# A change to a kernel

A Trainium2 kernel in raw Bass. Each change is traced through the code before it is run; then its result is given, and at the end why.

## The inputs

The reference program's inputs, by name, type and shape:

~~~text
L0_attn_x: float32 [8, 512, 128]
L0_attn_Wq: float32 [128, 128]
L0_attn_bq: float32 [128]
L0_attn_Wk: float32 [128, 128]
L0_attn_bk: float32 [128]
L0_attn_Wv: float32 [128, 128]
L0_attn_bv: float32 [128]
L0_attn_Wo: float32 [128, 128]
L0_attn_bo: float32 [128]
L0_ffn_W1: float32 [8, 128, 512]
L0_ffn_b1: float32 [8, 512]
L0_ffn_W2: float32 [8, 512, 128]
L0_ffn_b2: float32 [8, 128]
L0_ffn_Wr: float32 [128, 8]
L0_ffn_br: float32 [8]
L1_attn_Wq: float32 [128, 128]
L1_attn_Wk: float32 [128, 128]
L1_attn_Wv: float32 [128, 128]
L1_attn_Wo: float32 [128, 128]
L1_ffn_router_w: float32 [16, 128]
L1_ffn_router_b: float32 [16]
L1_ffn_w1: float32 [16, 128, 512]
L1_ffn_b1: float32 [16, 512]
L1_ffn_w2: float32 [16, 512, 128]
L1_ffn_b2: float32 [16, 128]
~~~

## The kernel

This version passes the check below. Parts that the changes do not touch are left out, as marked.

~~~python
from contextlib import ExitStack
import concourse.bass as bass
import numpy as np
from concourse import mybir
ALU = mybir.AluOpType
ACT = mybir.ActivationFunctionType
F32 = mybir.dt.float32
BF16 = mybir.dt.bfloat16
I32 = mybir.dt.int32
U32 = mybir.dt.uint32
AX_X = mybir.AxisListType.X
P = 128
D = 128
BATCHES, SEQ = 8, 512
TOKENS = BATCHES * SEQ
NT = TOKENS // P
GT = SEQ // P
NG = NT // GT
# ... lines 19 to 25 left out
E0, S0 = 8, 2
E1, S1 = 16, CAPACITY // P
MAIN, SHORT = 3, S1 - 3
MOE = [dict(E=E0, S=S0, tiles=TOKENS * 2 // (S0 * P) + E0 - 1), dict(E=E1, S=MAIN, tiles=2 * E1)]
assert CAPACITY == S1 * P and NG * E1 == P
PAIRS = 2 * TOKENS
REGION = TOKENS + S0 * P
PADDING = float(2 ** 20)
SPARE = MOE[0]["tiles"] * S0 * P - PAIRS
ROW = D + 1
WROW = FC * P + FC * D + FC + D
FFN0, ATTN, FFN1, LINATTN = range(4)
SUBLAYERS = [FFN0, ATTN, FFN0, FFN1, LINATTN, FFN1]
# ... lines 39 to 44 left out
GROUPS = NG * 4
QK_RING = 4
HI_RING = 3
AHEAD = 2
V_RING = 3
EARLY = 8
LATE = 16
# ... lines 52 to 57 stand in the diff
def constant_layout():
    at, out = 0, {}
    for name, n in [("ident", P), ("before", P), ("ones", P), ("tokid", NT), ("eoff", E1),
                    ("region", E1), ("spare", BLOCKS), ("segrow", NG * E0 + 1), ("segstep", NG * E0),
# ... lines 62 to 66 left out
def constants():
# ... lines 68 to 74 left out
    put("before", p[:, None] < p[None, :])
    put("ones", 1.0)
    put("tokid", np.arange(NT)[None, :] * P + p[:, None])
    put("eoff", np.arange(E1))
    put("region", np.arange(E1) * REGION)
    put("spare", PAIRS + np.arange(BLOCKS)[None, :] * P + p[:, None])
    put("segrow", np.append(np.tile(np.arange(E0) * REGION, NG), E0 * REGION))
    put("segstep", np.tile(np.where(np.arange(E0) < E0 - 1, 1, 1 - E0), NG) * (np.arange(NG * E0) < NG * E0 - 1))
    put("tile", p[:, None])
    put("tilerow", p[:, None] * (S0 * P))
# ... lines 85 to 91 left out
    put("rope_s", np.sin(ang) * np.where(dim < HD // 2, -1.0, 1.0)[:, None])
    return c
WEIGHTS = [("r0", E0), ("rb0", GT * E0), ("wq", D), ("wqr", D), ("wk", D), ("wkr", D), ("wv", D), ("wo", D),
# ... lines 95 to 98 left out
    at, out = 0, {}
# ... lines 100 to 103 left out
def build(nc, x_in, cst_in, w_in, ex0_in, ex1_in, out):
# ... lines 105 to 108 left out
    with ctx:
        def sb(name, shape, dt=F32):
            return ctx.enter_context(nc.sbuf_tensor(name, shape, dt))
        def sem(name):
            return ctx.enter_context(nc.semaphore(name))
        X = sb("X", [P, NT, D])
        CST = sb("CST", [P, CN])
        WT = sb("WT", [P, WN])
        BST = sb("BST", [P, NT, 6])
        LN = sb("LN", [P, 12, NT])
        MEAN, RSTD = LN[:, 0, :], LN[:, 1, :]
        YC = sb("YC", [P, 2, 2, GT, D])
        GATE = sb("GATE", [P, 2, NT])
# ... lines 122 to 126 left out
        def cst(name):
            a, n = CL[name]
            return CST[:, a:a + n]
# ... lines 130 to 132 left out
        ident = cst("ident")
# ... lines 134 to 152 left out
        cv = Carver()
# ... lines 154 to 158 left out
        PL = cv([2, GT, E1])
# ... lines 160 to 162 left out
        BEST = cv([2, NT])
        PICK = cv([2, NT])
        R1 = cv([20, NT])
        SLOT = cv([2, NT], U32)
        SEG = cv([E0 + NG * E0 + 1])
        SW = cv([5, NG * E0 + 1])
        SC = cv([4])
        ET = cv([1], I32)
        TS = cv([1], I32)
        CNT = cv([E0], I32)
        XRB = cv([2, 2, GT, ROW])
        RKB = cv([2, GT * E0])
# ... lines 175 to 181 stand in the diff
        ID = cv([BLOCKS], U32)
        KEY = cv([3, E1])
        LOWER = cv([E1, E1])
        behind = cv.at
        cv = Carver()
        cv.at = shared
# ... lines 188 to 206 left out
        cv = Carver()
        cv.at = behind
# ... lines 209 to 220 left out
        FILL = sb("FILL", [P, S1, ROW])
        ones_bf = sb("ones_bf", [P, P], BF16)
        before_bf = sb("before_bf", [P, P], BF16)
        BUFS = [nc.dram_tensor("dispatched0", (E0 * REGION + SPARE, ROW), F32).ap(),
                nc.dram_tensor("dispatched1", (E1 * REGION, ROW), F32).ap(),
# ... lines 226 to 237 stand in the diff
        s_stats, s_rk = sem("batch_stats_ready"), sem("ranks_copied")
        s_lg, s_lgc = sem("logits_done"), sem("logits_copied")
        s_gap, s_ex = sem("score_gap_ready"), sem("gap_exp_ready")
        s_id = sem("tile_ids_ready")
        s_sum = sem("choices_summed")
        s_mask, s_rank = sem("chosen_ready"), sem("ranks_done")
# ... lines 244 to 250 stand in the diff
        s_y, s_yc = sem("y_done"), sem("y_copied")
        s_yo = [sem(f"y_scattered{r}") for r in range(BLOCKS // S0)]
# ... lines 253 to 260 left out
        s_st1, s_rs1 = sem("front_stats_ready"), sem("front_rstd_ready")
# ... lines 262 to 267 left out
        s_va, s_fill = sem("v_copied"), sem("stack_filled")
# ... lines 269 to 272 left out
        s_m, s_mr = sem("max_scores_done"), sem("max_done")
# ... lines 274 to 289 left out
        def ffn_of(L):
            return sum(k in (FFN0, FFN1) for k in SUBLAYERS[:L])
        FFNS = [k for k in SUBLAYERS if k in (FFN0, FFN1)]
        def moe_of(f):
            return MOE[0 if FFNS[f] == FFN0 else 1]
# ... lines 295 to 304 stand in the diff
            return sum(16 * size(f, tau) for tau in range(r, n, out_ring(f)))
        def out_ring(f):
            return BLOCKS // moe_of(f)["S"]
        def size(f, tau):
            return SHORT if moe_of(f)["E"] == E1 and tau >= E1 else moe_of(f)["S"]
        def late_to(b):
# ... lines 311 to 316 stand in the diff
            return L > 0 and SUBLAYERS[L - 1] == ATTN
        def prepares(L):
            return SUBLAYERS[L] == FFN0 and L + 1 < len(SUBLAYERS) and SUBLAYERS[L + 1] == ATTN
        def combined_within(L):
            return NG - 2 if prepares(L) or carries(L) else 0
        def carries(L):
            return SUBLAYERS[L] == FFN0 and L + 1 < len(SUBLAYERS) and SUBLAYERS[L + 1] == FFN1
        def hidden_route(L):
            return L > 0
        def buffer_of(L):
            return BUFS[0 if SUBLAYERS[L] == FFN0 else sum(k == FFN1 for k in SUBLAYERS[:L + 1])]
        def tiles_to(b):
            return min(MOE[0]["tiles"], ((b + 1) * GT * P * 2 + E0 * (S0 * P - 1)) // (S0 * P))
        def rows0(L):
            return NG * sum(k in (ATTN, LINATTN) for k in SUBLAYERS[:L])
        def start_of(b):
            return tiles_to(b) + 6 if b < NG - 2 else MOE[0]["tiles"] + 1 + 2 * (b - NG + 2)
# ... lines 334 to 353 left out
        def batch(n):
            return 0 <= n < NG
# ... lines 356 to 366 left out
                self.eng.wait_ge(self.s, self.n)
        @block.sync
# ... lines 369 to 375 stand in the diff
                    sp.dma_start(WT[:, 0:ROUTER], w_in[:, 0:ROUTER]).then_inc(s_wr, 16)
            sp.dma_start(WT[:, ROUTER:WN], w_in[:, ROUTER:WN]).then_inc(s_wt, 16)
            sp.dma_start(CST[:, rope:CN], cst_in[:, rope:CN]).then_inc(s_rope_in, 16)
            def clear_experts(buf, e, s_done):
                sp.dma_start(buf[e * REGION:e * REGION + CAPACITY, :].rearrange("(p r) c -> p r c", p=P),
# ... lines 381 to 385 left out
            for a in range(E0 * REGION, E0 * REGION + SPARE, S0 * P):
                sp.dma_start(BUFS[0][a:a + S0 * P, :].rearrange("(p r) c -> p r c", p=P),
                             FILL[:, 0:S0, :]).then_inc(s_cleared, 16)
# ... lines 389 to 408 left out
            def load_stacks(G):
                b, g, r, z = G // 4, G % 4, G % QK_RING, G % HI_RING
                q, k = [QKD[b, w].rearrange("a (d h) t -> (a d) (h t)", h=HEADS) for w in range(2)]
                own = slice(4 * g * SEQ, 4 * (g + 1) * SEQ)
                upper = slice((4 * g + 2) * SEQ, 4 * (g + 1) * SEQ)
# ... lines 414 to 417 left out
                sp.dma_start(QS[0:QK_ROWS, r].rearrange("r h t -> r (h t)"), q[:, own]).then_inc(s_st[r], 16)
                sp.dma_start(KS[0:QK_ROWS, r].rearrange("r h t -> r (h t)"), k[:, own]).then_inc(s_st[r], 16)
                sp.dma_start(QH[HALF:P, z].rearrange("r h t -> r (h t)"), q[0:HALF, upper]).then_inc(s_hi_in[z], 16)
                sp.dma_start(KH[HALF:P, z].rearrange("r h t -> r (h t)"), k[0:HALF, upper]).then_inc(s_hi_in[z], 16)
            def moe(L):
                f = ffn_of(L)
# ... lines 424 to 475 stand in the diff
                    sp.wait_ge(s_fill, 2)
                    sp.wait_ge(s_qd, STORES)
                    load_stacks(0)
                if S == S0:
# ... lines 480 to 486 left out
                if prepares(L):
                    load_stacks(1)
                    load_stacks(2)
            def attention(L):
# ... lines 491 to 501 left out
                for G in range(-1, GROUPS):
                    b, g = G // 4, G % 4
                    if HI_RING <= G + 3 < GROUPS:
# ... lines 505 to 507 left out
                    if 0 <= G + 1 < GROUPS:
# ... lines 509 to 513 left out
            for L, kind in enumerate(SUBLAYERS):
                if kind in (FFN0, FFN1):
# ... lines 516 to 520 left out
        def _(pool):
            nc.gpsimd.memset(FILL[:, :, 0:D], 0.0).then_inc(s_zero, 1)
            chain = Chain(pool, s_pool_chain)
# ... lines 524 to 529 stand in the diff
            def moe(L):
                f = ffn_of(L)
                m, T0 = moe_of(f), TILES0[ffn_of(L)]
                S, tiles = m["S"], m["tiles"]
                if L == 0:
                    for t in range(NT):
# ... lines 536 to 540 left out
                    pool.wait_ge(s_disp, 16 * 2 * NT)
                    pool.memset(QS[64:STACK], 0.0).then_inc(s_fill, 1)
                    pool.memset(KS[64:STACK], 1.0).then_inc(s_fill, 1)
                def scatter(tau):
                    r, at = tau % out_ring(f), tau % out_ring(f) * S
# ... lines 546 to 548 left out
                    for s in range(at, at + size(f, tau)):
                        pool.indirect_dma_start(YK, bass.IndirectOffsetOnAxis(ap=ID[:, s:s + 1], axis=0),
# ... lines 551 to 556 left out
                        pool.wait_ge(s_row, NG * (f + 1) + b + 1)
                        pool.wait_ge(s_slot, NG * (f + 1) + b + 1)
                    send(L + 1, b * GT + j, k)
# ... lines 560 to 565 stand in the diff
                            sent += 1
                if carries(L):
                    for n in range(sent, 2 * NT):
                        send_next(n)
            def linear(L):
                f = ffn_of(L + 1)
                def deviation_of(b, s_in, s_out, n):
                    a = [LN[:, k, b * GT:b * GT + GT] for k in range(12)]
# ... lines 574 to 587 left out
                for i in range(NG + 2):
# ... lines 589 to 591 left out
                        deviation_of(i + 2, s_l1v, s_l1d, i + 3 - FRONTS)
                    if batch(i - 2):
                        dispatch(i - 2, 1)
# ... lines 595 to 604 stand in the diff
                    pool.wait_ge(s_hi, b)
                    pool.tensor_tensor(QR[:, :, :], QF[:, :, :], QP[:, 0], ALU.subtract).then_inc(s_r1, 1)
                    pool.wait_ge(s_mid, b)
# ... lines 608 to 628 stand in the diff
                chain.many(pool.tensor_tensor(a[2], me, mo, ALU.add),
                           pool.tensor_tensor(a[3], me, mo, ALU.subtract),
                           pool.tensor_tensor(a[4], m2e, m2o, ALU.add))
                chain.many(pool.tensor_scalar(a[0], a[2], 0.5, None, ALU.mult),
                           pool.tensor_tensor(a[5], a[3], a[3], ALU.mult))
                chain(pool.tensor_scalar(a[8], a[5], D / 4.0, None, ALU.mult))
                chain(pool.tensor_tensor(a[10], a[8], a[4], ALU.add))
                chain(pool.tensor_scalar(a[6], a[10], 1.0 / D, LN_EPS, ALU.mult, ALU.add))
                chain(pool.tensor_tensor(a[9], a[6], a[7], ALU.pow))
                chain(pool.tensor_tensor(a[10], a[9], a[9], ALU.mult))
                chain(pool.tensor_tensor(a[11], a[10], a[6], ALU.mult))
                chain(pool.tensor_scalar(a[10], a[11], -0.5, 1.5, ALU.mult, ALU.add))
                return pool.tensor_tensor(a[1], a[9], a[10], ALU.mult)
            def route_tags(L, r):
                u, cols = r % 2, slice(r * GT, r * GT + GT)
                if r >= 2:
                    pool.wait_ge(s_batch[u], 16 * 2 * GT * (r // 2))
                for k in range(2):
                    chain(pool.tensor_scalar(XRB[:, u, k, :, D], cst("tokid")[:, cols], float(k * TOKENS), None, ALU.add))
            def route_rows(L, r):
                u, t0 = r % 2, r * GT
                cols = slice(t0, t0 + GT)
                rows = XRB[:, u]
                pool.wait_ge(s_stats, r + 1)
                chain(deviation(cols))
                route_tags(L, r)
                for j in range(GT):
                    ins = pool.tensor_scalar(rows[:, 0, j, 0:D], X[:, t0 + j, :], MEAN[:, t0 + j:t0 + j + 1],
                                             RSTD[:, t0 + j:t0 + j + 1], ALU.subtract, ALU.mult)
# ... lines 658 to 664 stand in the diff
                w = RKB[:, u, :].rearrange("p (a b) -> p a b", a=GT)
                half = PL[:, 0, :, 0:E]
                n = NG * f + r + 1
                m_ = MB[:, u].rearrange("p a b -> p (a b)")[:, 0:GT * E].rearrange("p (a b) -> p a b", a=GT)
                pool.wait_ge(s_mask, n)
                chain(pool.tensor_tensor(half[:, 0:2], m_[:, 0:2], m_[:, 2:4], ALU.add))
                chain(pool.tensor_tensor(SUMF[:, 0:E], half[:, 0], half[:, 1], ALU.add))
                more = pool.tensor_tensor(SUM[:, r + 1, 0:E], SUM[:, r, 0:E], SUMF[:, 0:E], ALU.add)
                if r == NG - 1:
                    more.then_inc(s_sum, 1)
                else:
                    chain(more)
                pool.wait_ge(s_rk, r + 1)
                chain(pool.tensor_tensor(w, w, cst("region")[:, 0:E].unsqueeze(1).to_broadcast((P, GT, E)), ALU.add))
                chain(pool.tensor_tensor(PL[:, :, :, 0:E], OH[:, :, :, 0:E],
                                         w.unsqueeze(1).to_broadcast((P, 2, GT, E)), ALU.mult))
                chain(pool.tensor_tensor(PL[:, :, :, 8:12], PL[:, :, :, 0:4], PL[:, :, :, 4:8], ALU.add))
                chain(pool.tensor_tensor(PL[:, :, :, 12:14], PL[:, :, :, 8:10], PL[:, :, :, 10:12], ALU.add))
                chain(pool.tensor_tensor(R1[:, 9:11, cols].unsqueeze(3), PL[:, :, :, 12:13], PL[:, :, :, 13:14],
                                         ALU.add))
                pool.tensor_copy(SLOT[:, :, cols], R1[:, 9:11, cols]).then_inc(s_slot, 1)
                pool.wait_ge(s_slot, n)
# ... lines 687 to 692 stand in the diff
                if kind in (FFN0, FFN1):
                    moe(L)
# ... lines 695 to 699 left out
        def _(act):
            def front_single(b):
# ... lines 702 to 704 left out
                for j in range(GT):
                    t = b * GT + j
                    ins = act.activation(XS[:, b % 2, j, :], X[:, t, :], ACT.Identity,
                                         bias=LN[:, 8, t:t + 1], scale=RSTD[:, t:t + 1])
                ins.then_inc(s_l1x, 1)
            def scale_rows(b, z):
                act.wait_ge(s_fn, z + b + 1)
                for j in range(GT):
                    t = b * GT + j
                    ins = act.activation(XR[:, 0, t, 0:D], X[:, t, :], ACT.Identity,
                                         bias=LN[:, 8, t:t + 1], scale=RSTD[:, t:t + 1])
# ... lines 716 to 730 left out
            def moe(L):
                f = ffn_of(L)
                m, T0 = moe_of(f), TILES0[ffn_of(L)]
                S, tiles = m["S"], m["tiles"]
                func = ACT.Gelu_apprx_tanh if SUBLAYERS[L] == FFN0 else ACT.Gelu
                if L == 0:
                    route(L)
                if S == S0:
                    act.wait_ge(s_fill0, 1)
                    act.wait_ge(s_tiles, first_kind(f) + 1)
                    for e in range(E0 // 2, E0):
                        end = act.value_load(CNT[0:1, e:e + 1], min_val=e * REGION, max_val=e * REGION + TOKENS)
                        act.dma_start(BUFS[0][bass.ds(end, S0 * P), :].rearrange("(p r) c -> p r c", p=P),
                                      FILL[:, 0:S0, :]).then_inc(s_tails, 16)
                act.wait_ge(s_gap, f + 1)
                act.activation(R1[:, 5, :], R1[:, 4, :], ACT.Exp).then_inc(s_ex, 1)
                def gelus(tau):
                    r, S = tau % RING, size(f, tau)
                    for q in range(FC):
# ... lines 750 to 752 left out
                        act.activation(HT[:, tau % PAIR, q, 0:S * P], hidden_chunk(S, q),
                                       func, bias=WE[:, r, 2 * DFF + q:2 * DFF + q + 1]).then_inc(s_g, 1)
# ... lines 755 to 757 left out
                def first_rows():
                    act.wait_ge(s_d0, 1)
                    for j in range(GT):
                        ins = act.activation(XS[:, 0, j, :], X[:, j, :], ACT.Identity,
                                             bias=LN[:, 8, j:j + 1], scale=RSTD[:, j:j + 1])
# ... lines 763 to 772 left out
                for c in range(0, LAST_STEP + 1 if carries(L) else tiles):
                    if c < tiles:
# ... lines 775 to 778 left out
                    if prepares(L):
# ... lines 780 to 796 left out
                    for b in range(FRONTS):
                        if SUBLAYERS[L] == FFN1 and front_of(b) == c + 3:
                            wait_outputs(act, f, late_to(b))
                            load_outputs(act, L, b)
                    for b in range(2):
                        if SUBLAYERS[L] == FFN1 and L + 1 < len(SUBLAYERS) and front_of(b) + 2 == c:
                            front_single(b)
            def attention(L):
# ... lines 805 to 817 left out
                def ranks(r, n=7):
                    act.wait_ge(s_rank, NG * ffn_of(L + 1) + r + 1)
                    act.activation(RKB[:, r % 2, :], bank(n, 0, GT * E0), ACT.Copy).then_inc(s_rk, 1)
                def last_deviation():
                    cols = slice((NG - 1) * GT, NG * GT)
                    act.wait_ge(s_v7, 1)
                    act.activation(LN[:, 8, cols], LN[:, 6, cols], ACT.Sqrt).then_inc(s_d7, 1)
# ... lines 825 to 847 left out
                def step(G, j):
# ... lines 849 to 881 left out
                for G in range(4 - EARLY, GROUPS + LATE):
                    for j in range(4):
                        step(G, j)
            def linear(L):
                f = ffn_of(L + 1)
                def centre(rows, b, s, s_mid, n):
                    act.wait_ge(s, n)
                    for j in range(GT):
                        t = b * GT + j
                        ins = act.activation(rows[:, j, 0:D], X[:, t, :], ACT.Identity, bias=LN[:, 8, t:t + 1])
# ... lines 892 to 964 left out
            for L, kind in enumerate(SUBLAYERS):
                if kind in (FFN0, FFN1):
# ... lines 967 to 972 left out
            for b in range(NG):
                act.wait_ge(s_comb, NG * (len(FFNS) - 1) + b + 1)
                act.dma_start(res[:, b * GT:b * GT + GT, :], X[:, b * GT:b * GT + GT, :]).then_inc(s_out, 16)
        @block.tensor
        def _(pe):
# ... lines 978 to 989 left out
            def route(L):
                E = E0
# ... lines 992 to 1022 left out
            def moe(L):
                f = ffn_of(L)
                m, T0 = moe_of(f), TILES0[ffn_of(L)]
                E, S, tiles = m["E"], m["S"], m["tiles"]
                if L == 0:
                    route(L)
                if S == S0:
# ... lines 1030 to 1033 left out
                pe.wait_ge(s_slot, NG * (f + 1))
                if E == E1:
                    pe.wait_ge(s_sum1, f - 1)
# ... lines 1037 to 1044 stand in the diff
                        mm = pe.transpose(bank(4, P * s, P * s + P), XP[:, r, s, 0:D], ident)
# ... lines 1046 to 1052 stand in the diff
                            pe.wait_ge(s_g, tau * FC + (T0 * FC + q + 1 - FC))
                        pe.matmul(hidden_chunk(size(f, tau), q), WE[:, r, q * P:q * P + P], XPT[:, tau % PAIR, 0:N],
                                  start=True, stop=True).then_inc(s_h, 1)
                def outputs(tau):
                    r = tau % RING
# ... lines 1058 to 1060 left out
                    for s in range(size(f, tau)):
                        for q in range(FC):
                            mm = pe.matmul(bank(6, P * s, P * s + P), HT[:, tau % PAIR, q, P * s:P * s + P],
                                           WE[:, r, DFF + q * D:DFF + q * D + D], start=(q == 0), stop=(q == FC - 1))
# ... lines 1065 to 1103 left out
                for c in range(1, LAST_STEP + 1 if carries(L) else tiles + 1):
                    if c + 1 < tiles:
# ... lines 1106 to 1109 left out
                    if c < tiles:
# ... lines 1111 to 1116 left out
                    if prepares(L):
# ... lines 1118 to 1127 left out
                    if c <= tiles:
                        outputs(c - 1)
            def attention(L):
# ... lines 1131 to 1152 left out
                def maxima(G, j, w):
                    n = 2 * j + w
                    head, a, r, z = n // GT, n % GT, G % QK_RING, G % HI_RING
                    if 8 * G + n >= 2:
                        pe.wait_ge(s_mr, 8 * G + n - 1)
# ... lines 1158 to 1209 left out
                def step(G, j, read):
# ... lines 1211 to 1217 left out
                    if j == 0 and G == GROUPS:
                        pe.wait_ge(s_mr, 8 * GROUPS)
# ... lines 1220 to 1381 left out
            for L, kind in enumerate(SUBLAYERS):
                if kind in (FFN0, FFN1):
# ... lines 1384 to 1389 left out
        def _(dve):
            chain = Chain(dve, s_dve)
            def group_stats(t0):
                for j in range(GT):
                    ins = dve.bn_stats(BST[:, bass.ds(t0 + j, 1), :].rearrange("p a b -> p (a b)"),
                                       X[:, bass.ds(t0 + j, 1), :].rearrange("p a b -> p (a b)"))
                return ins
            def gather(g, b, k):
                if k == 0:
                    dve.wait_ge(s_yin[b % 2], 32 * (NG // 2 * g + b // 2 + 1))
                for j in range(GT):
                    t = b * GT + j
                    ins = dve.scalar_tensor_tensor(out=X[:, t, :], in0=YC[:, b % 2, k, j, :],
                                                   scalar=GATE[:, k, t:t + 1], in1=X[:, t, :],
# ... lines 1404 to 1409 left out
            def inverse_deviation(b, done=s_fn):
                cols = slice(b * GT, b * GT + GT)
                a = [LN[:, k, cols] for k in range(12)]
# ... lines 1413 to 1422 left out
            def moments(b):
                t0 = b * GT
                chain(group_stats(t0))
                chain.many(*[dve.bn_aggr(LN[:, 0:10:9, t], BST[:, t, :]) for t in range(t0, t0 + GT)])
            def scores_in(b, E, logits, n):
                dve.wait_ge(s_lg, n)
                dve.tensor_tensor(LG[:, :, 0:E], logits.rearrange("p (a b) -> p a b", a=GT),
                                  wt("rb0" if E == E0 else "rb1").rearrange("p (a b) -> p a b", a=GT), ALU.add)\
# ... lines 1431 to 1436 left out
            def chosen_out(b, E, n):
                u, cols = b % 2, slice(b * GT, b * GT + GT)
                oh = OH[:, :, :, 0:E]
                dve.tensor_copy(BEST[:, :, cols].rearrange("p k t -> p t k"), TOP[:, u, :, 0:2]).then_inc(s_dve, 1)
                chain.n += 1
                chain(dve.tensor_copy(PICK[:, :, cols].rearrange("p k t -> p t k"), WHICH[:, u, :, 0:2]))
                for k in range(2):
                    ins = dve.tensor_tensor(oh[:, k], cst("eoff")[:, 0:E].unsqueeze(1).to_broadcast((P, GT, E)),
                                            PICK[:, k, cols].unsqueeze(2).to_broadcast((P, GT, E)), ALU.is_equal)
# ... lines 1446 to 1455 left out
            def place(b, E, ranks, n):
                cols = slice(b * GT, b * GT + GT)
                dve.wait_ge(s_rank, n)
                ins = dve.tensor_tensor(WF[:, :, 0:E], ranks.rearrange("p (a b) -> p a b", a=GT),
                                        cst("region")[:, 0:E].unsqueeze(1).to_broadcast((P, GT, E)), ALU.add)
# ... lines 1461 to 1467 left out
                chain(dve.tensor_reduce(R1[:, 9:11, cols], PL[:, :, :, 0:E], AX_X, ALU.add))
                dve.tensor_copy(SLOT[:, :, cols], R1[:, 9:11, cols]).then_inc(s_slot, 1)
            def ids():
                for k in range(2):
                    dve.tensor_scalar(XR[:, k, :, D], cst("tokid"), float(k * TOKENS), None, ALU.add).then_inc(s_dve, 1)
                    chain.n += 1
                chain(dve.memset(SUM[:, 0], 0.0))
            def normalise(L, i, u, *waits):
                for s, n in waits:
                    dve.wait_ge(s, n)
                for j in range(GT):
                    t = i * (2 * GT) + (GT * u + j)
                    ins = dve.tensor_scalar(XS[:, u, j, :], X[:, bass.ds(t, 1), :].rearrange("p a b -> p (a b)"),
                                            MEAN[:, bass.ds(t, 1)], RSTD[:, bass.ds(t, 1)],
                                            ALU.subtract, ALU.mult)
                ins.then_inc(s_xs, 1)
            def rope(b, n):
                rc, rs = cst("rope_c"), cst("rope_s")
# ... lines 1486 to 1500 left out
                                  wt("bv").rearrange("p (h d) -> p h d", h=HEADS).unsqueeze(1)
                                  .to_broadcast((P, GT, HEADS, HD)), ALU.add).then_inc(s_va, 1)
# ... lines 1503 to 1509 stand in the diff
                dve.wait_ge(s_cst, 16)
                dve.tensor_copy(before_bf[:, :], cst("before"))
                chain(dve.tensor_copy(ones_bf[:, :], cst("ones")))
# ... lines 1513 to 1528 left out
            def moe(L):
                f = ffn_of(L)
                m, T0 = moe_of(f), TILES0[ffn_of(L)]
                E, S, tiles = m["E"], m["S"], m["tiles"]
# ... lines 1533 to 1535 left out
                if E == E0:
# ... lines 1537 to 1541 left out
                    dve.tensor_tensor(CNT[:, :], bank(6, n - E, n), cst("region")[:, 0:E], ALU.add).then_inc(s_dve, 1)
                    chain.n += 1
                    chain(dve.tensor_scalar(SW[:, 0, 0:n], bank(6, 0, n), 1.0 / (S * P),
                                            (S * P - 1.0) / (S * P) - 0.5 + 0.5 / (S * P), ALU.mult, ALU.add))
                    chain(dve.tensor_scalar(SEG[:, E:E + n], SW[:, 0, 0:n], 2.0 ** 23, -2.0 ** 23, ALU.add, ALU.add))
                    chain(dve.tensor_tensor(SW[:, 1, 0:n], SEG[:, E:E + n], SEG[:, 0:n], ALU.subtract))
                    chain(dve.tensor_tensor_scan(SW[:, 2, :], cst("ones")[:, 0:n + 1], SW[:, 1, :], 0.0,
                                                 ALU.mult, ALU.add))
                    dve.tensor_scalar(SW[:, 0, 0:n], SW[:, 2, 0:n], cst("tile"), None, ALU.is_le).then_inc(s_dve, 1)
                    chain.n += 1
                    chain(dve.tensor_tensor(SW[:, 3, :], SEG[:, E:E + n + 1], SW[:, 2, :], ALU.subtract))
                    dve.tensor_tensor(SW[:, 1, 0:n], SW[:, 0, 0:n], cst("segstep"), ALU.mult).then_inc(s_dve, 1)
                    chain.n += 1
                    chain(dve.scalar_tensor_tensor(out=SW[:, 4, :], in0=SW[:, 3, :], scalar=float(S * P),
                                                   in1=cst("segrow"), op0=ALU.mult, op1=ALU.add))
# ... lines 1557 to 1562 left out
                    dve.tensor_copy(ET[:, :], SC[:, 0:1]).then_inc(s_dve, 1)
                    chain.n += 1
                    dve.wait_ge(s_dve, chain.n)
                    dve.tensor_tensor(TS[:, :], SC[:, 2:3], cst("tilerow"), ALU.add).then_inc(s_tiles, 1)
# ... lines 1567 to 1572 left out
                if E == E0:
                    for k in range(2):
                        chain(dve.tensor_scalar(GATE[:, k, :], gates[k], 0.5, None, ALU.mult))
                else:
                    for k in range(2):
                        chain(dve.scalar_tensor_tensor(out=r[14], in0=PICK[:, k, :], scalar=-float(REGION),
# ... lines 1579 to 1587 left out
                def tile_in(tau):
# ... lines 1589 to 1591 left out
                    n_ = size(f, tau) * P
                    dve.tensor_copy(XPT[:, tau % PAIR, 0:n_], bank(4, 0, n_)).then_inc(s_xpc, 1)
                def tile_out(tau):
                    r_, n_, S_ = tau % RING, tau % out_ring(f), size(f, tau)
# ... lines 1596 to 1602 stand in the diff
                                      WE[:, r_, WROW - D:WROW].unsqueeze(1).to_broadcast((P, S_, D)), ALU.add)\
                       .then_inc(s_yc, 1)
                def late_table():
# ... lines 1606 to 1608 left out
                    chain(dve.tensor_scalar(few, bank(5, 0, n), float(MAIN * P), None, ALU.is_le))
                    chain(dve.tensor_reduce(KEY[:, 0, :], few.rearrange("p (b e) -> p e b", e=E), AX_X, ALU.add))
                    chain(dve.scalar_tensor_tensor(out=KEY[:, 1, :], in0=KEY[:, 0, :], scalar=float(E), in1=cst("eoff"),
# ... lines 1612 to 1615 left out
                    chain(dve.tensor_scalar(KEY[:, 2, :], KEY[:, 0, :], cst("tile"), None, ALU.is_equal))
                    chain(dve.tensor_tensor(KEY[:, 0, :], KEY[:, 2, :], cst("eoff"), ALU.mult))
                    chain(dve.tensor_reduce(SC[:, 0:1], KEY[:, 0, :], AX_X, ALU.add))
                    chain(dve.tensor_copy(ET[:, :], SC[:, 0:1]))
                    dve.tensor_scalar(TS[:, :], SC[:, 0:1], float(REGION), float(MAIN * P), ALU.mult, ALU.add)\
# ... lines 1621 to 1635 left out
                for c in range(1, LAST_STEP + 1 if carries(L) else tiles + 1):
                    if c + 1 < tiles:
                        tile_in(c + 1)
                    for b in fronts:
                        if front_of(b) == c:
                            gather(f, b, 0)
                        if front_of(b) == c - 1 and L + 1 < len(SUBLAYERS):
                            moments(b)
                    if prepares(L):
# ... lines 1645 to 1654 left out
                    if c <= tiles:
                        tile_out(c - 1)
                    if prepares(L):
                        for b in early_starting(L, c):
                            gather(f, b, 1)
                            group_stats(b * GT).then_inc(s_st1, 1)
                        if c == FIRST + 1:
                            dve.wait_ge(s_st1, 1)
                            chain.many(*[dve.bn_aggr(LN[:, 0:10:9, t], BST[:, t, :]) for t in range(GT)])
# ... lines 1664 to 1683 left out
                    for b in fronts:
                        if front_of(b) == c:
                            gather(f, b, 1)
                        if front_of(b) == c - 1 and L + 1 < len(SUBLAYERS):
# ... lines 1688 to 1701 left out
                if L == len(SUBLAYERS) - 1:
# ... lines 1703 to 1708 left out
            def attention(L):
                def combine_front(b, k):
                    gather(ffn_of(L - 1), b, k)
                    if k == 1:
                        group_stats(b * GT).then_inc(s_st1, 1)
                def norm_front(b):
                    normalise(L, b // 2, b % 2, (s_rs1, b))
                def maxima(G, j, w):
# ... lines 1717 to 1719 left out
                    dve.tensor_reduce(MX[:, G % 2, head:4:2, a],
                                      PS[:, 1024 * w:1024 * w + 1024].rearrange("p (a b) -> p a b", a=2),
                                      AX_X, ALU.max).then_inc(s_mr, 1)
                def negmax(G):
                    mx = MX[:, G % 2].rearrange("p a b -> p (a b)")
                    dve.wait_ge(s_mr, 8 * G + 8)
# ... lines 1726 to 1742 left out
                def residual(b):
                    dve.wait_ge(s_op, b + 1)
                    xb = X[:, b * GT:b * GT + GT, :]
# ... lines 1746 to 1750 left out
                def last_rows():
                    b, u = NG - 1, (NG - 1) % 2
                    a = [LN[:, k, b * GT:b * GT + GT] for k in range(12)]
# ... lines 1754 to 1776 left out
                def step(G, j):
# ... lines 1778 to 1939 left out
~~~

## The check

Each version is built for the chip and then run in the instruction-level simulator with its race detector on. The run must end, and the outputs must be finite and agree with the reference within bounds. A version can fail by a data race, a semaphore race, a deadlock, NaN or inf, wrong values, a read of memory that it has not written, or a refusal by the build. The simulator fills memory that was never written with NaN and refuses most reads of bytes that still belong to an earlier tile.

## Change 1, to the kernel above

~~~diff
--- before.py
+++ after.py
@@ -52,6 +52,7 @@
 XCHUNKS = NG
 ROUTER = E0 + GT * E0
 RING = 4
+XRING = 8
 PAIR = 2
 BLOCKS = 20
 FRONTS = 4
@@ -175,7 +176,7 @@
         shared = cv.at
         XR = cv([2, NT, ROW])
         WE = cv([RING, WROW])
-        XP = cv([RING, MAIN, ROW])
+        XP = cv([XRING, MAIN, ROW])
         XPT = cv([PAIR, MAIN * P])
         HT = cv([PAIR, FC, MAIN * P])
         YS = cv([BLOCKS, D])
@@ -226,12 +227,11 @@
                 nc.dram_tensor("dispatched2", (E1 * REGION, ROW), F32).ap()]
         YK = nc.dram_tensor("expert_out", (PAIRS + BLOCKS * P, D), F32).ap()
         QKD = nc.dram_tensor("qk_products", (BATCHES, 2, PRODUCTS, P, SEQ), BF16).ap()
-        s_x = [sem(f"x_loaded{c}") for c in range(XCHUNKS)]
+        s_rows = [sem(f"rows_in{c}") for c in range(max(XCHUNKS, XRING))]
         s_cst, s_wt = sem("cst_loaded"), sem("weights_loaded")
         s_zero, s_fill0 = sem("zeros_made"), sem("fill_rows_made")
         s_cleared, s_cleared2 = sem("scratch_cleared"), sem("second_scratch_cleared")
         s_dve, s_pool_chain = sem("dve_step"), sem("pool_step")
-        s_var, s_sd = sem("variance_ready"), sem("deviation_ready")
         s_xs, s_tr, s_xt = sem("xs_ready"), sem("xs_transposed"), sem("xt_ready")
         s_row = sem("rows_copied")
         s_batch = [sem(f"batch_dispatched{u}") for u in range(2)]
@@ -244,7 +244,6 @@
         s_counts, s_tiles, s_tails = sem("counts_done"), sem("tiles_ready"), sem("tails_cleared")
         s_sum1, s_counts1, s_late = sem("last_choices_summed"), sem("late_counts_done"), sem("late_tiles_ready")
         s_slot, s_disp = sem("slots_ready"), sem("rows_dispatched")
-        s_xp = [sem(f"tile_rows_in{r}") for r in range(RING)]
         s_we = [sem(f"expert_in{r}") for r in range(RING)]
         s_xpt, s_xpc = sem("tile_transposed"), sem("tile_copied")
         s_h, s_g = sem("hidden_done"), sem("gelu_done")
@@ -295,10 +294,11 @@
         def first_kind(f):
             return sum(k == FFN0 for k in FFNS[:f])
         TILES0 = [sum(moe_of(j)["tiles"] for j in range(f)) for f in range(len(FFNS) + 1)]
-        def rounds(f, r):
-            return len(range(r, moe_of(f)["tiles"], RING))
-        def rounds0(f, r):
-            return sum(rounds(j, r) for j in range(f))
+        def expert_loads(f, tau):
+            return sum(len(range(tau % RING, moe_of(j)["tiles"], RING)) for j in range(f)) + tau // RING + 1
+        def row_loads(f, tau):
+            before = sum(len(range(tau % XRING, moe_of(j)["tiles"], XRING)) for j in range(f))
+            return (tau % XRING < XCHUNKS) + before + tau // XRING + 1
         def scattered0(f, r):
             return sum(scattered(j, r, moe_of(j)["tiles"]) for j in range(f))
         def scattered(f, r, n):
@@ -311,6 +311,9 @@
             return E1 + min(E1, (b + 1) * GT * P * 2 // (MAIN * P + 1))
         def front_of(b):
             return late_to(b) + 6
+        def sent_for(L):
+            n = sum(k in (FFN0, FFN1) and not under_attention(j) for j, k in enumerate(SUBLAYERS[:L + 1]))
+            return 16 * 2 * NT * n
         def hidden_chunk(S, q):
             return bank(q, 0, S * P)
         def under_attention(L):
@@ -369,7 +372,7 @@
         def _(sp):
             xs, n = x_in.rearrange("(t p) d -> p t d", p=P), NT // XCHUNKS
             for c in range(XCHUNKS):
-                sp.dma_start(X[:, n * c:n * c + n, :], xs[:, n * c:n * c + n, :]).then_inc(s_x[c], 16)
+                sp.dma_start(X[:, n * c:n * c + n, :], xs[:, n * c:n * c + n, :]).then_inc(s_rows[c], 16)
                 if c == 0:
                     rope = CL["rope_c"][0]
                     sp.dma_start(CST[:, 0:rope], cst_in[:, 0:rope]).then_inc(s_cst, 16)
@@ -424,52 +427,57 @@
                 m, T0 = moe_of(f), TILES0[ffn_of(L)]
                 S, tiles, ex = m["S"], m["tiles"], ex_in[SUBLAYERS[L] == FFN1]
                 buf = buffer_of(L)
-                def where(tau):
+                def row_of(tau):
                     if S == S0:
-                        row = sp.value_load(TS[tau:tau + 1, 0:1], min_val=0, max_val=E0 * REGION + SPARE - S0 * P)
-                        e = sp.value_load(ET[tau:tau + 1, 0:1], min_val=0, max_val=E0 - 1)
-                        return row, e
+                        t, n = TS, tau
+                        return sp.value_load(t[n:n + 1, 0:1], min_val=0, max_val=E0 * REGION + SPARE - S0 * P)
                     if tau < E1:
-                        return tau * REGION, tau
+                        return tau * REGION
                     if tau == E1:
                         sp.wait_ge(s_late, f - 1)
                     n = tau - E1
-                    row = sp.value_load(TS[n:n + 1, 0:1], min_val=0, max_val=(E1 - 1) * REGION + MAIN * P)
-                    e = sp.value_load(ET[n:n + 1, 0:1], min_val=0, max_val=E1 - 1)
-                    return row, e
-                def rows_in(r, row, S=S):
-                    sp.dma_start(XP[:, r, 0:S, :], buf[bass.ds(row, S * P), :]
-                                 .rearrange("(j p) c -> p j c", p=P)).then_inc(s_xp[r], 16)
-                def expert_in(r, e):
-                    sp.dma_start(WE[:, r, :], ex[bass.ds(e, 1)].rearrange("o p n -> p (o n)"))\
-                      .then_inc(s_we[r], 16)
+                    return sp.value_load(TS[n:n + 1, 0:1], min_val=0, max_val=(E1 - 1) * REGION + MAIN * P)
+                def expert_of(tau):
+                    if S == S0:
+                        t, n = ET, tau
+                        return sp.value_load(t[n:n + 1, 0:1], min_val=0, max_val=E0 - 1)
+                    if tau < E1:
+                        return tau
+                    n = tau - E1
+                    return sp.value_load(ET[n:n + 1, 0:1], min_val=0, max_val=E1 - 1)
+                def rows_in(tau):
+                    if tau < tiles:
+                        r, S_ = tau % XRING, size(f, tau)
+                        sp.dma_start(XP[:, r, 0:S_, :], buf[bass.ds(row_of(tau), S_ * P), :]
+                                     .rearrange("(j p) c -> p j c", p=P)).then_inc(s_rows[r], 16)
+                def expert_in(tau):
+                    sp.dma_start(WE[:, tau % RING, :], ex[bass.ds(expert_of(tau), 1)].rearrange("o p n -> p (o n)"))\
+                      .then_inc(s_we[tau % RING], 16)
+                soon = 0
                 if S == S0:
                     sp.wait_ge(s_tiles, first_kind(f) + 1)
                     for e in range(E0 // 2):
                         end = sp.value_load(CNT[0:1, e:e + 1], min_val=e * REGION, max_val=e * REGION + TOKENS)
                         sp.dma_start(buf[bass.ds(end, S0 * P), :].rearrange("(p r) c -> p r c", p=P),
                                      FILL[:, 0:S0, :]).then_inc(s_tails, 16)
-                first = [where(r) for r in range(RING)]
-                for r in range(RING):
-                    expert_in(r, first[r][1])
+                if not soon:
+                    for tau in range(RING):
+                        expert_in(tau)
                 if S == S0:
                     sp.wait_ge(s_tails, 16 * E0 * (first_kind(f) + 1))
                 if under_attention(L):
                     for u in range(2):
                         sp.wait_ge(s_batch[u], 16 * 2 * GT * (NG // 2))
                 else:
-                    sp.wait_ge(s_disp, 16 * 2 * NT * sum(k in (FFN0, FFN1) and not under_attention(j)
-                                                         for j, k in enumerate(SUBLAYERS[:L + 1])))
+                    sp.wait_ge(s_disp, sent_for(L))
                 if f == 0:
                     sp.wait_ge(s_cleared, CLEARED)
-                for r in range(RING):
-                    rows_in(r, first[r][0])
-                for tau in range(RING, tiles):
-                    r = tau % RING
-                    row, e = where(tau)
+                for tau in range(soon, XRING if not soon else soon + XRING - RING):
+                    rows_in(tau)
+                for tau in range(max(soon, RING), tiles):
                     sp.wait_ge(s_yc, T0 + tau - (RING - 1))
-                    rows_in(r, row, size(f, tau))
-                    expert_in(r, e)
+                    rows_in(tau + XRING - RING)
+                    expert_in(tau)
                     if prepares(L):
                         first_stacks(tau)
                 if prepares(L):
@@ -524,6 +532,7 @@
             pool.wait_ge(s_zero, 1)
             pool.memset(FILL[:, :, D:D + 1], PADDING).then_inc(s_fill0, 1)
             pool.wait_ge(s_fill0, 1)
+            chain(pool.memset(LN[:, 7, :], -0.5))
             def send(L, t, k):
                 pool.indirect_dma_start(buffer_of(L), bass.IndirectOffsetOnAxis(ap=SLOT[:, k, t:t + 1], axis=0),
                                         XR[:, k, t, :], None).then_inc(s_disp, 16)
@@ -560,6 +569,9 @@
                 sent = 0
                 for tau in range(tiles):
                     scatter(tau)
+                    if prepares(L) and tau == start_of(1) + 2:
+                        pool.wait_ge(s_fill, 2)
+                        deviations(1)
                     for n in range(2):
                         if carries(L) and place_of(sent // (2 * GT)) <= tau:
                             send_next(sent)
@@ -595,10 +607,6 @@
                     if batch(i):
                         deviation_of(i, s_l2v, s_l2d, i + 1)
             def attention(L):
-                def deviations(b):
-                    cols = slice(b * GT, b * GT + GT)
-                    pool.wait_ge(s_st1, b + 1)
-                    deviation(cols).then_inc(s_rs1, 1)
                 def rotate(b):
                     pool.wait_ge(s_rope, 4 * b + 4)
                     pool.tensor_tensor(QF[:, :, :], QF[:, :, :], QT[:, :, :], ALU.add).then_inc(s_rot, 1)
@@ -608,21 +616,24 @@
                     pool.tensor_tensor(QP[:, 2], QR[:, :, :], QP[:, 1], ALU.subtract).then_inc(s_lo, 1)
                 pool.wait_ge(s_fill, 2)
                 pool.wait_ge(s_st1, 1)
-                chain(pool.memset(LN[:, 7, :], -0.5))
                 chain(pool.memset(SUM[:, 0], 0.0))
                 for b in range(-EARLY // 4, NG + 1):
                     if batch(b - 4):
-                        route_send(L + 1, b - 4)
+                        route_send(L + 1, b - 4, 16 * (b - 1) + 6)
                     if batch(b - 2):
                         route_rows(L + 1, b - 2)
                     if batch(b + 1) and b + 1 > 0:
                         rotate(b + 1)
-                    if batch(b + 2) and b + 2 > 0:
+                    if batch(b + 2) and b + 2 > 1:
                         deviations(b + 2)
                 route_send(L + 1, NG - 3)
                 route_send(L + 1, NG - 2)
                 route_tags(L + 1, NG - 1)
                 route_send(L + 1, NG - 1)
+            def deviations(b):
+                cols = slice(b * GT, b * GT + GT)
+                pool.wait_ge(s_st1, b + 1)
+                deviation(cols).then_inc(s_rs1, 1)
             def deviation(cols):
                 me, m2e, mo, m2o = [BST[:, cols, k] for k in (1, 2, 4, 5)]
                 a = [LN[:, k, cols] for k in range(12)]
@@ -658,7 +669,7 @@
                 ins.then_inc(s_xs2, 1)
                 pool.wait_ge(s_xs2, r + 1)
                 pool.tensor_copy(rows[:, 1, :, 0:D], rows[:, 0, :, 0:D]).then_inc(s_row, 1)
-            def route_send(L, r):
+            def route_send(L, r, step=None):
                 f, u, t0, E = ffn_of(L), r % 2, r * GT, E0
                 cols = slice(t0, t0 + GT)
                 rows = XRB[:, u]
@@ -687,6 +698,8 @@
                 pool.wait_ge(s_row, n)
                 for j in range(GT):
                     for k in range(2):
+                        if step is not None:
+                            pool.wait_ge(s_mr, min(2 * (step + 2 * j + k) + 8 * AHEAD, 8 * GROUPS))
                         pool.indirect_dma_start(BUFS[0], bass.IndirectOffsetOnAxis(ap=SLOT[:, k, t0 + j:t0 + j + 1], axis=0),
                                                 rows[:, k, j, :], None).then_inc(s_batch[u], 16)
             for L, kind in enumerate(SUBLAYERS):
@@ -1037,8 +1050,8 @@
                     pe.matmul(bank(5, 0, NG * E).rearrange("p (a b) -> p a b", b=E), ones_bf[:, :],
                               SUM[:, 1:NG + 1, 0:E], start=True, stop=True).then_inc(s_counts1, 1)
                 def turn(tau):
-                    r, S = tau % RING, size(f, tau)
-                    pe.wait_ge(s_xp[r], 16 * (rounds0(f, r) + tau // RING + 1))
+                    r, S = tau % XRING, size(f, tau)
+                    pe.wait_ge(s_rows[r], 16 * row_loads(f, tau))
                     if tau > 0:
                         pe.wait_ge(s_xpc, T0 + tau)
                     for s in range(S):
@@ -1046,7 +1059,7 @@
                     mm.then_inc(s_xpt, 1)
                 def hidden(tau):
                     r, N = tau % RING, size(f, tau) * P
-                    pe.wait_ge(s_we[r], 16 * (rounds0(f, r) + tau // RING + 1))
+                    pe.wait_ge(s_we[r], 16 * expert_loads(f, tau))
                     pe.wait_ge(s_xpc, T0 + tau + 1)
                     for q in range(FC):
                         if tau > 0:
@@ -1503,7 +1516,7 @@
             def route(L):
                 E = E0
                 def moments_of(b):
-                    dve.wait_ge(s_x[b], 16)
+                    dve.wait_ge(s_rows[b], 16)
                     moments(b)
                     inverse_deviation(b)
                 moments_of(0)
@@ -1596,7 +1609,7 @@
                     own = slice(n_ * S, n_ * S + S_)
                     if tau >= out_ring(f):
                         dve.wait_ge(s_yo[n_], scattered(f, n_, tau) + scattered0(f, n_))
-                    dve.tensor_tensor(ID[:, own], XP[:, r_, 0:S_, D], cst("spare")[:, own],
+                    dve.tensor_tensor(ID[:, own], XP[:, tau % XRING, 0:S_, D], cst("spare")[:, own],
                                       ALU.min).then_inc(s_id, 1)
                     dve.wait_ge(s_y, T0 + tau + 1)
                     dve.tensor_tensor(YS[:, own, :], bank(6, 0, S_ * P).rearrange("p (a b) -> p a b", a=S_),
~~~

### Trace

1. Hunks, in order.
 - `XRING = 8`; `XP` grows from 4 to 8 slots of `[MAIN, ROW]`.
 - `s_x` and `s_xp` merge into `s_rows`; `s_var`, `s_sd` go.
 - `rounds`/`rounds0` become `expert_loads` and `row_loads`; `sent_for` is new.
 - SP: `where` splits into `row_of` and `expert_of`; rows are fetched 8 tiles ahead, experts stay 4 ahead.
 - Pool: `memset(LN[:, 7, :], -0.5)` moves to the start of the program; `deviations(1)` moves into the first FFN; `route_send` gains waits on `s_mr`.
 - PE and DVE: `turn`, `hidden`, `moments_of` and the `ID` read use the new names and indices.

2. Space. `XP` adds 4*3*129*4 = 6192 bytes per partition, and `XPT`, `HT`, `YS`, `ID`, `KEY`, `LOWER` and everything carved from `behind` move up by that. The other carvings and FC are left out, so no total can be formed. Which attention buffers, also carved from `shared`, lie over the moved ones is equally unprinted.

3. Is `s_rows` counted right with two users? NG = 32/4 = 8, so XCHUNKS = 8 and each of the 8 semaphores gets one X chunk: value 16. `row_loads(0, 0)` = 1+0+0+1 = 2, so PE waits for 32. Tile 8 waits for 48. MOE 0 has 64+7 = 39 tiles: slots 0 to 6 take 5 loads, slot 7 takes 4 (7, 15, 23, 31). In f = 1, tile 0 waits for 16*(1+5+0+1) = 112, which is X, five loads and this one. MOE 1 has 32 tiles, 4 per slot. The counts agree.

4. Can DVE's `wait_ge(s_rows[b], 16)` be met by a tile load instead of the X load? The first `rows_in` follows `sp.wait_ge(s_disp, sent_for(L))`, which needs all 64 first-layer dispatches. Those need the statistics of every batch, hence DVE's eight waits already passed. Only the X load can meet them.

5. Two loads of one slot in flight would break the count, since the Trainium skill says a DMA's increments arrive piecewise. The first trip issues tiles 0 to 7 into slots 0 to 7. At tau = 4, SP waits `s_yc >= T0+1` and loads tile 8 into slot 0: tile 0 has finished. At tau = 20 it waits T0+17 and loads tile 24 into slot 0, last held by tile 16, finished. At tau = 34 it loads tile 38 into slot 6 after T0+31, so tile 30 is done; tau = 35 to 38 meet `if tau < tiles`. PE's wait for the older load lies upstream of that `s_yc`, so the older load has landed.

6. Readers of the slot: PE's transposes and DVE's `XP[:, tau % XRING, 0:S_, D]`. The transpose feeds `s_xpt`, the copy `s_xpc`, then hidden, gelu, output, `s_y` and finally `s_yc`. The `ID` instruction precedes the `s_yc` instruction on DVE, whose wait on `s_y` stands between them; the Trainium skill calls VectorE's queue strict FIFO, and a held successor starts only after the pipe empties. The index matches the loader's `tau % XRING`, and `WE` keeps `r_`.

7. Across layers, could tiles 4 to 7 of the next FFN overwrite slots still in use? Initial row loads remain behind `s_disp` or both `s_batch` totals, which need every batch combined and thus all earlier tiles out. Under attention, the last batch's routing likewise comes after its residual. The initial expert loads keep their old place and their old ring.

8. `ET` is now read after the `s_yc` wait rather than before. Could the next table overwrite it? The last read, tau = 38, feeds expert load 38, which PE waits for before tile 38's output; DVE writes the next table after that output in its own order. `TS` is read earlier than before, but always after `s_tiles`, whose increment is on the `TS` write.

9. Late tiles: `row_of(16)` now waits `s_late >= f-1` at tau = 12, with rows 0 to 15 and experts 0 to 11 issued. `expert_of(16)` has no wait of its own but runs later on the same SP. Does the table need tile 12 or more? PE's count matmul stands ahead of its tile loop and depends on `s_sum1`. DVE's call of `late_table` is not printed, so its exact step is open; nothing printed ties it to a late tile.

10. `deviations(1)`: `tiles_to(1)` = (2048+2040)//256 = 15, `start_of(1)` = 21, so Pool runs it after `scatter(23)`. It waits for `s_st1 >= 2`. DVE increments in `early_starting`, apparently at c = 17 and c = 21, while tile 23 leaves at c = 24. Batch 1 needs only 15 tiles, already scattered. `s_fill` was raised twice by Pool itself. Attention now starts from `b + 2 > 1`, so batch 1 is done once and `s_rs1` keeps its numbers. The nested function is defined before the final loop calls it.

11. Its operands: `LN[:, 7, :]` is set and chained at program start. The first layer's `inverse_deviation` runs between that and the use; its body is partly left out, so a write of row 7 there cannot be excluded. The printed writes, `bn_aggr` to rows 0 and 9, ACT's Sqrt to row 8 and Pool's rows 0 to 6 and 8 to 11 (row 1 last), spare row 7. Batch 1's old columns were consumed by ACT before dispatch.

12. Pool's new throttle: GROUPS = 32, so `s_mr` ends at 256. For b = 4, step = 54: waits 124 to 138. For b = 8, step = 118: 252, 254, then 256 by the cap. All are reachable values. While Pool waits in iteration b, maxima must reach at most 32b+10, group 4b+1. That batch was rotated in iteration b-1, and deviations for b+1 were done there too. In PE steps this is about G = 4b-1 with AHEAD = 2. A cycle would need a step before that to depend on `rotate(b+1)`, `route_rows(b-2)` or `deviations(b+2)`. The former batch's maxima start at group 4b+4, reached at G = 4b+2. The placement of the row transposes is left out.

13. Weighed: counts, slot reuse and table lifetimes close. The riskiest new access is the eight-deep `XP` load, closed by `sp.wait_ge(s_yc, T0 + tau - (RING - 1))` paired with `rows_in(tau + XRING - RING)`. The remaining doubts are a deadlock through the `s_mr` waits, row 7, and space; no printed line produces any of them. The forecast is a pass.

Verdict before the run: it passes the check (chance of passing: 69 in 100).

### Result

The version passed the check. It also gave the right result on a Trainium2 chip.

## Why change 1 passed

A near version failed with a data race:

~~~text
RaceCondition: Serialization hazard (Pool instruction with Q7 core 0 writing SBUF partitions 64-79 then Pool instruction with Q7 core 4 writing SBUF partitions 64-79): the earlier instruction is Pool instruction #73 and engine Pool is only synchronized with Pool instructions through #7 when the current instruction issues; two Q7 cores both reading, or both writing, the same 16 SBUF partitions at the same time can corrupt data and hang the Pool engine (seen on trn2 hardware). Make the Pool engine wait for the earlier instruction's completion before it issues the current one.
Earlier instruction:
[cut]
~~~

From that version to this one:

~~~diff
--- before.py
+++ after.py
@@ -571,4 +571,5 @@
                     scatter(tau)
                     if prepares(L) and tau == start_of(1) + 2:
+                        pool.wait_ge(s_fill, 2)
                         deviations(1)
                     for n in range(2):
~~~

The easiest place to break was `deviations(1)`, which this change moves into the first FFN, before attention. `pool.wait_ge(s_fill, 2)` in front of it keeps it right. `s_fill` counts the completion of `pool.memset(QS[64:STACK], 0.0)` and `pool.memset(KS[64:STACK], 1.0)`.

The rule is a settled fact: in a Pool compute instruction the Q7 cores are counted from the operand's start partition. The memsets start at 64, so core 0 writes partitions 64-79. `deviation` writes `LN` columns from partition 0, so core 4 writes 64-79. Program order does not hold one core back for another: the Trainium skill's GPSIMD Engine Reference says consecutive Pool instructions are not a barrier between cores.

The near version lacks only that wait, and the run reports exactly core 0, then core 4, on partitions 64-79, with Pool synchronized only through #7. #73 is likely the `QS` or `KS` memset, the printed Pool compute instructions that start at 64, and the later one likely the first `tensor_tensor` of `deviation`. The kernel before the change had the same wait at the head of attention, ahead of its `deviations` calls.

The trace in hindsight. The forecast was right, but step 10 reached the deciding line without its reason. "`s_fill` was raised twice by Pool itself" shows that the wait can be met, not that Pool needs it against its own memsets at partition 64. Step 13 put the riskiest access at the `XP` ring instead; that ring does close.

Step 3 is false in "64+7 = 39 tiles": 8192 // 256 is 32, and 32+7 = 39. The slot counts and the wait of 112 stand. Step 8's "`TS` is read earlier than before" is false for tiles 0 to 3: `where` read them ahead of the first expert loads, and `row_of` now reads them after the dispatch waits, still behind `s_tiles`.

Steps 2, 9, 11 and 12 rested partly on left-out lines, and step 10 guessed at `early_starting`. The pass settles space, row 7 and the feared deadlock on `s_mr` for this build.

To carry over. When Pool work moves ahead of a wait on Pool's own semaphore, compare its start partitions with those of the Pool instructions that the wait covers: where both read, or both write, overlapping ranges, different starts can put different Q7 cores on the same 16 partitions, and then a completion wait or an explicit drain has to order them.
